# A change to a kernel

A Trainium2 kernel in raw Bass. Each change is traced through the code before it is run; then its result is given, and at the end why.

## The inputs

The reference program's inputs, by name, type and shape:

~~~text
x: float32 [128, 64, 128]
ctx_1024: float32 [128, 64, 128]
mask_BxS2_if0: int32 [128, 64]
mask_1x1xSxS2_if1: int32 [1, 1, 64, 64]
L0_attn_Wq: float32 [128, 128]
L0_attn_bq: float32 [128]
L0_attn_Wk: float32 [128, 128]
L0_attn_bk: float32 [128]
L0_attn_Wv: float32 [128, 128]
L0_attn_bv: float32 [128]
L0_attn_dist_emb: float32 [255, 8]
L0_attn_Wo: float32 [128, 128]
L0_attn_bo: float32 [128]
L0_attn_ln_gamma: float32 [128]
L0_attn_ln_beta: float32 [128]
L0_xattn_Wk: float32 [128, 128]
L0_xattn_bk: float32 [128]
L0_xattn_Wv: float32 [128, 128]
L0_xattn_bv: float32 [128]
L0_xattn_Wq: float32 [128, 128]
L0_xattn_bq: float32 [128]
L0_xattn_Woff: float32 [80, 128]
L0_xattn_boff: float32 [80]
L0_xattn_Wo: float32 [128, 128]
L0_xattn_bo: float32 [128]
L0_ffn_w1: float32 [8, 128, 64]
L0_ffn_b1: float32 [8, 64]
L0_ffn_w2: float32 [8, 64, 128]
L0_ffn_b2: float32 [8, 128]
L0_ffn_centroids: float32 [8, 128]
L0_ffn_w_route: float32 [8, 128]
L1_attn_Wq: float32 [256, 128]
L1_attn_Wkv_down: float32 [64, 128]
L1_attn_Wk_up: float32 [256, 64]
L1_attn_Wv_up: float32 [256, 64]
L1_attn_Wo: float32 [128, 256]
L1_xattn_Wq: float32 [128, 128]
L1_xattn_bq: float32 [128]
L1_xattn_Wk: float32 [128, 128]
L1_xattn_bk: float32 [128]
L1_xattn_Wv: float32 [128, 128]
L1_xattn_bv: float32 [128]
L1_xattn_Wo: float32 [128, 128]
L1_xattn_bo: float32 [128]
L1_ffn_gate_W: float32 [128, 8]
L1_ffn_gate_b: float32 [8]
L1_ffn_expert_W: float32 [8, 128, 128]
L1_ffn_expert_b: float32 [8, 128]
~~~

## The kernel

This version passes the check below. Parts that the changes do not touch are left out, as marked.

~~~python
from contextlib import ExitStack
import concourse.bass as bass
from concourse import mybir
F32 = mybir.dt.float32
F16 = mybir.dt.float16
BF16 = mybir.dt.bfloat16
I32 = mybir.dt.int32
ALU = mybir.AluOpType
ACT = mybir.ActivationFunctionType
AX = mybir.AxisListType.X
# ... lines 11 to 17 stand in the diff
NK = 5
HP = H16 // 2
NS = HP * NK * 2
LAT = 64
E = 8
# ... lines 23 to 25 left out
NEG = -1e9 * float(D8) ** 0.5
EPS_LN = 1e-5
QT = 4
M_SLOTS = 4
UNITS = 512
# ... lines 31 to 43 stand in the diff
    "f1_xT": 1, "f1_shifted": 1, "f1_exp": 1, "f1_p": 1, "f1_rank": 1,
})
# ... lines 46 to 48 left out
def psum_plan():
# ... lines 50 to 55 left out
                before = list(d)[len(d) - n] if len(d) >= n else None
                d[(name, g)] = (len(d) % n, len(d) // n, before)
# ... lines 58 to 65 stand in the diff
        f"{_l}_A": [("M", f"{_l}_xT")],
        f"{_l}_B": [("M", f"{_l}_qk"), ("M", f"{_l}_v")],
# ... lines 68 to 74 left out
STAGE_USES.update({
    "g0_A": [("M", "g0_xT")],
# ... lines 77 to 84 stand in the diff
    "f0_B": [("M", "f0_lg"), ("M", "f0_h")],
    "f0_C": [("M", "f0_gT")],
# ... lines 87 to 104 stand in the diff
    READ_BY[f"g0_s{_n}"] = ("g0_sampled", _n + 1)
def spread(ap, axis, n):
    u = ap.unsqueeze(axis)
    shape = list(u.shape)
    shape[axis] = n
    return u.broadcast_to(shape)
def decoder_kernel(nc, A, out):
    tok = lambda a: a.rearrange("b s d -> (b s) d").rearrange("(t p) d -> t p d", p=P)
    x_t, ctx_t, out_t = tok(A["x"]), tok(A["ctx"]), tok(out)
    rel = nc.dram_tensor("rel_scores", [B, S, H16, S], F32, kind="Internal").ap()
    rel_t = rel.rearrange("b l h r -> (b l) (h r)").rearrange("(t p) n -> t p n", p=P)
    with ExitStack() as ctx:
        def sb(name, shape, dt=F32, c=ctx):
            return c.enter_context(nc.sbuf_tensor(name, shape, dt))
        def sem(name):
            return ctx.enter_context(nc.semaphore(name))
        psS = ctx.enter_context(nc.psum_tensor("psS", [P, 2, 2 * UNITS], F32))
        psM = ctx.enter_context(nc.psum_tensor("psM", [P, M_SLOTS, UNITS], F32))
        loaded_weights = sem("loaded_weights")
        prepared = sem("prepared")
        x4_loaded = sem("x4_loaded")
        rel_stored = sem("rel_stored")
        tiles_loaded = sem("tiles_loaded")
        out_stored = sem("out_stored")
        sig = {n: sem(n) for n in SIGNALS}
# ... lines 130 to 135 stand in the diff
        for name, a in A.items():
            if name in ("x", "ctx") or name.startswith("rel_") or name.startswith("bc_"):
                continue
            W[name] = sb("w_" + name, list(a.shape), a.dtype)
        for name, a in A.items():
            if name.startswith("bc_"):
                W[name] = sb("w_" + name, [P, a.shape[-1]])
        c_normT = sb("c_normT", [P, 2 * E])
# ... lines 144 to 152 stand in the diff
        with ExitStack() as c0:
            cn = sb("cn", [E, P], c=c0)
# ... lines 155 to 159 left out
            m2 = sb("m2", [P, S], I32, c=c0)
            with nc.Block() as block:
# ... lines 162 to 179 left out
                def _(dve):
                    steps = [0]
                    def link(ins):
                        steps[0] += 1
                        ins.then_inc(dve_step, 1)
                        dve.wait_ge(dve_step, steps[0])
# ... lines 186 to 194 stand in the diff
                    for p in range(2):
                        dve.tensor_scalar(lsel[:, p, :], W["seq_of_tile"][:, p * TILES:(p + 1) * TILES], lrow[:, 1:2],
                                          None, ALU.mult).then_inc(prepared, 1)
                    link(dve.tensor_tensor(cn2[:, :], W["centroids"][:, :], W["centroids"][:, :], ALU.mult))
                    dve.tensor_reduce(css[:, 0:1], cn2[:, :], AX, ALU.add).then_inc(prepared, 1)
# ... lines 200 to 225 left out
        with ExitStack() as c1:
# ... lines 227 to 259 left out
            with ExitStack() as c2:
# ... lines 261 to 268 left out
                with nc.Fori(0, HP // 2) as it:
                    with nc.Block() as block:
# ... lines 271 to 319 left out
                        def _(sp):
                            for j in range(2):
                                for c in range(NCH // 2):
                                    sp.wait_ge(q_free, j * NCH + 2 * c + 2)
# ... lines 324 to 327 left out
        plan = psum_plan()
        def gs(name, shape, dt=F32):
# ... lines 330 to 378 stand in the diff
            if isinstance(who, tuple):
                after(pe, who[0], g, who[1])
            else:
                after(pe, who, g)
        def fullM(eng, name, g):
            s, n, _ = plan["M"][(name, g)]
            eng.wait_ge(m_full[s], n + 1)
            return psM[:, s, :]
        def takeM(pe, name, g):
            s, _, before = plan["M"][(name, g)]
            if before:
                await_reader(pe, before)
            return psM[:, s, :], m_full[s]
# ... lines 392 to 406 left out
        with nc.Block() as block:
# ... lines 408 to 424 left out
                    pool.memset(table[g][:], 0.0).then_inc(pool_step, 1)
            @block.sync
# ... lines 427 to 433 stand in the diff
            with nc.Block() as block:
# ... lines 435 to 443 stand in the diff
                        sp.dma_start(out_t[bass.ds(it * G + g, 1)].rearrange("o p d -> (o p) d"), x_out[g][:, :]).then_inc(
                            out_stored, 16)
                @block.tensor
                def _(pe):
                    def transpose_x(l, g):
# ... lines 449 to 455 stand in the diff
                            mm = pe.transpose(ps[:, P:2 * P], c_in[g][:, :], ident[:, :])
                        mm.then_inc(full, 1)
# ... lines 458 to 532 left out
                    def sample_inputs(g):
# ... lines 534 to 539 left out
                        for b in range(2):
                            for e in range(2):
                                for p in range(2):
                                    mm = pe.matmul(dst[S * p:S * p + S, b, e, :, :], cT[g][:, b * S + e:(b + 1) * S + e],
                                                   W["g0_wkv"][:, p * P:(p + 1) * P], start=True, stop=True)
                        mm.then_inc(full, 1)
                    def offsets(g):
                        after(pe, "g0_qT", g)
                        ps, full = takeM(pe, "g0_off", g)
                        pe.matmul(ps[:, 0:NS], qk_sb[g][:, 0, :], W["g0_woff"][:, :], start=True, stop=True).then_inc(full, 1)
                    def transpose_idx(g):
                        after(pe, "g0_idx", g)
                        ps, full = takeM(pe, "g0_idxT", g)
# ... lines 553 to 572 stand in the diff
                                    for part in range(3):
# ... lines 574 to 580 stand in the diff
                        after(pe, "f0_xT", g)
                        ps, full = takeM(pe, "f0_lg", g)
                        pe.matmul(ps[:, 0:2 * E], xT[g][:, :], c_normT[:, :], start=True, stop=True).then_inc(full, 1)
                        ps, full = takeM(pe, "f0_h", g)
                        for c in range(4):
                            mm = pe.matmul(ps[:, c * P:(c + 1) * P], W["f0_w1"][:, c * P:(c + 1) * P], xT[g][:, :],
# ... lines 587 to 592 left out
                    def spread_gates(g):
                        after(pe, "f0_gatesT", g)
                        ps, full = takeM(pe, "f0_gb", g)
                        for c in range(4):
                            mm = pe.matmul(ps[:, c * P:(c + 1) * P], W["expert_rows"][:, c * P:(c + 1) * P],
                                           latT[g][0:E, :], start=True, stop=True)
                        mm.then_inc(full, 1)
                    def experts_out(g):
                        after(pe, "f0_gated", g)
                        ps, full = takeM(pe, "f0_o", g)
                        for c in range(4):
# ... lines 604 to 622 stand in the diff
                            if stage in run:
                                run[stage](g)
# ... lines 625 to 634 left out
                def _(act):
                    def copy_xT(l, g):
# ... lines 637 to 639 left out
                        if l == "a0":
                            ins = act.copy(cT[g][:, 0:P], ps[:, P:2 * P])
                            ins.then_inc(sig["a0_cT"], 1)
                            after(act, "a0_cT", g)
                    def copy_qk(l, g):
                        ps = fullM(act, f"{l}_qk", g)
                        if l == "a1":
# ... lines 647 to 654 stand in the diff
                        n = heads_of[l][0] * S
                        after(act, f"{l}_shifted", g)
                        act.activation(probs[g][:, 0:n], probs[g][:, 0:n], ACT.Exp,
                                       scale=R32 if l == "a1" else R8).then_inc(sig[f"{l}_probs"], 1)
# ... lines 659 to 664 stand in the diff
                        act.copy(attT[g][:, 0:n, :].rearrange("p c q -> p (c q)"), ps[:, 0:n * P]).then_inc(sig[f"{l}_ctxT"], 1)
                    def latent(g):
                        ps = fullM(act, "a1_lat", g)
                        act.copy(latT[g][:, :], ps[0:LAT, 0:P]).then_inc(sig["a1_latent"], 1)
                    def high_parts(g):
                        after(act, "g0_kv", g)
                        act.copy(kvc[g][:, 0, :], kv[g][:, :]).then_inc(sig["g0_hi"], 1)
                        after(act, "g0_rest", g)
                        act.copy(kvc[g][:, 1, :], kv[g][:, :]).then_inc(sig["g0_mid"], 1)
                    def hats(g):
                        after(act, "g0_dist", g)
                        act.activation(dist[g][:, :, :], dist[g][:, :, :], ACT.Abs).then_inc(sig["g0_hat"], 1)
# ... lines 677 to 690 stand in the diff
                    def sample_exp(g):
                        after(act, "g0_shifted", g)
                        act.activation(small[g][:, 1, :], small[g][:, 1, :], ACT.Exp, scale=0.5 * R8).then_inc(sig["g0_probs"], 1)
                    def logits(g):
                        ps = fullM(act, "f0_lg", g)
                        act.copy(small[g][:, 2, 0:2 * E], ps[:, 0:2 * E]).then_inc(sig["f0_logits"], 1)
                        ps = fullM(act, "f0_h", g)
                        for c in range(4):
                            act.activation(hT[g][:, c * P:(c + 1) * P], ps[:, c * P:(c + 1) * P], ACT.Gelu,
                                           bias=W["f0_b1"][:, c:c + 1]).then_inc(sig["f0_h"], 1)
                    def gate_exp(g):
                        after(act, "f0_shifted", g)
                        act.activation(small[g][:, 1, 0:E], small[g][:, 1, 0:E], ACT.Exp).then_inc(sig["f0_exp"], 1)
# ... lines 704 to 714 stand in the diff
                        if stage == "g0_G":
# ... lines 716 to 731 left out
                def _(dve):
                    steps = [0]
                    def link(ins):
                        steps[0] += 1
                        ins.then_inc(dve_step, 1)
                        dve.wait_ge(dve_step, steps[0])
                    def bc(name, n=D):
                        return W["bc_" + name][:, 0:n]
                    def values(l, g):
# ... lines 741 to 744 left out
                        for p in range(2):
                            r = slice(S * p, S * p + S)
                            src = ps[r, 0:2 * n * d].rearrange("p (b n d) -> p b n d", b=2, n=n)
                            if l == "a1":
                                ins = dve.tensor_copy(v[r, :, :, p, 0:d], src)
                            else:
                                bias = spread(W[f"bc_{l}_bv"][r, :].rearrange("p (n d) -> p n d", n=n), 1, 2)
                                ins = dve.tensor_tensor(v[r, :, :, p, 0:d], src, bias, ALU.add)
                            ins.then_inc(sig[f"{l}_v"], 1)
                    def shift(l, g):
                        heads = heads_of[l][0]
                        n = heads * S
                        ps = fullS(dve, f"{l}_scores", g)
                        pr = probs[g][:, 0:n]
# ... lines 759 to 783 stand in the diff
                        o = ps[:, 0:heads * (d + 1)].rearrange("p (h d) -> p h d", h=heads)
                        link(dve.reciprocal(rmax[g][:, 0:heads].unsqueeze(2), o[:, :, d:d + 1]))
                        dve.tensor_tensor(att[g][:, 0:heads * d].rearrange("p (h d) -> p h d", h=heads), o[:, :, 0:d],
                                          spread(rmax[g][:, 0:heads], 2, d), ALU.mult).then_inc(sig[f"{l}_ctx"], 1)
# ... lines 788 to 792 left out
                    def residual(l, g):
                        ps = fullM(dve, f"{l}_o", g)
                        add = x_of[l][g][:, :] if l in ("a1", "f0") else xb[g][:, :]
                        if l in ("a0", "g0", "a2"):
                            after(dve, f"{l}_xb", g)
                        dve.tensor_tensor(hbuf[g][:, :], ps[:, 0:D], add, ALU.add).then_inc(sig[f"{l}_added"], 1)
                        after(dve, f"{l}_added", g)
                        if l == "a0":
                            link(norm("a0i", g, hbuf[g][:, :], None))
                            link(dve.tensor_tensor(hbuf[g][:, :], hbuf[g][:, :], bc("a0_gamma"), ALU.mult))
                            link(dve.tensor_tensor(hbuf[g][:, :], hbuf[g][:, :], bc("a0_beta"), ALU.add))
                            link(dve.tensor_tensor(hbuf[g][:, :], hbuf[g][:, :], x_in[g][:, :], ALU.add))
                        norm(l, g, x_to[l][g][:, :], None).then_inc(sig[f"{l}_x"], 1)
                        after(dve, f"{l}_x", g)
# ... lines 807 to 813 left out
                    def split_parts(g):
# ... lines 815 to 818 left out
                        for p in range(2):
                            r = slice(S * p, S * p + S)
                            for part in range(3):
                                dve.tensor_copy(table[g][r, part, p, :], kvc[g][r, part, :]).then_inc(sig["g0_table"], 1)
                    def positions(g):
# ... lines 824 to 834 stand in the diff
                        for e in range(2):
# ... lines 836 to 896 left out
                    def mixture(g):
                        ps = fullM(dve, "f1_gs", g)
                        lg = small[g][:, 2, :]
# ... lines 900 to 903 left out
                        dve.tensor_scalar(small[g][:, 1, 0:E], lg[:, 0:E], lg[:, 8:9], None, ALU.subtract).then_inc(sig["f1_shifted"], 1)
                    def mixture_gates(g):
                        lg = small[g][:, 2, :]
                        after(dve, "f1_exp", g)
# ... lines 908 to 914 stand in the diff
                        link(dve.tensor_scalar(lg[:, 24:32], lg[:, 24:32], 2.0, None, ALU.is_lt))
                        link(dve.tensor_scalar(lg[:, 32:40], lg[:, 16:24], 0.1, None, ALU.max))
# ... lines 917 to 935 stand in the diff
                            for g in range(G):
                                sampled_attention(g)
# ... lines 938 to 944 stand in the diff
                        for g in range(G):
# ... lines 946 to 953 stand in the diff
                    def link(ins):
# ... lines 955 to 971 stand in the diff
                        pool.tensor_tensor(xb[g][:, :], x_of[l][g][:, :], W[f"bc_{l}_bo"][:, :], ALU.add).then_inc(sig[f"{l}_xb"], 1)
# ... lines 973 to 1006 left out
                        pool.tensor_tensor(idx[g][:, :, 40:80], i0, i0, ALU.mult).then_inc(sig["g0_idx"], 1)
                        link(pool.tensor_tensor(dist[g][:, 0, :], w[2], w[1], ALU.subtract))
                        pool.tensor_scalar(dist[g][:, 1, :], dist[g][:, 0, :], -1.0, None, ALU.add).then_inc(sig["g0_dist"], 1)
                    def ranks_of(g):
# ... lines 1011 to 1021 left out
                        pool.tensor_tensor(r3, r3, e3, ALU.add).then_inc(sig["f1_rank"], 1)
                    def norm_of_x(g):
                        after(pool, "f0_sq", g)
                        pool.tensor_tensor(rstd[g][:, 1:2], rstd[g][:, 0:1], mhalf[:, :], ALU.pow).then_inc(sig["f0_rnorm"], 1)
                    for stage in STAGES:
# ... lines 1027 to 1034 stand in the diff
                            elif stage == "g0_C":
                                sampling_index(g)
# ... lines 1037 to 1041 left out
                                ranks_of(g)
                    for g in range(G):
# ... lines 1044 to 1050 stand in the diff
    c = np.ascontiguousarray
    p = np.arange(P)
# ... lines 1053 to 1117 left out
    a["mask_ss"] = c(i["mask_1x1xSxS2_if1"].reshape(S, S))
# ... lines 1119 to 1126 stand in the diff
    a["head16"] = (p[:, None] // D8 == np.arange(H16)[None]).astype(f)
    a["within4"] = (p[:, None] // D8 % 4 == np.arange(4)[None]).astype(f)
# ... lines 1129 to 1144 left out
~~~

## The check

Each version is built for the chip and then run in the instruction-level simulator with its race detector on. The run must end, and the outputs must be finite and agree with the reference within bounds. A version can fail by a data race, a semaphore race, a deadlock, NaN or inf, wrong values, a read of memory that it has not written, or a refusal by the build. The simulator fills memory that was never written with NaN and refuses most reads of bytes that still belong to an earlier tile. The race detector takes semaphore waits and drains, with what follows from them, as order. Queue order serves between TensorE's matmuls and transposes, except in the row-tile case below; on another engine it does not order a compute instruction's write after an earlier compute instruction's read, whatever the distance. It also counts as data races, when nothing orders them, two engines on one PSUM bank and 32-partition quadrant, reads included; two matmuls from different row tiles of one tiling mode into one bank and quadrant; and two Pool instructions in which different Q7 cores both read or both write the same 16 partitions, the cores being counted from each operand's start partition. A wait on an engine's compute instruction covers its earlier compute instructions. Most reads of SBUF or PSUM bytes last written under another tensor's name are refused, padding included.

## Change 1, to the kernel above

~~~diff
--- before.py
+++ after.py
@@ -11,7 +11,7 @@
 B, S, D = 128, 64, 128
 P = 128
 TILES = B * S // P
-G = 2
+G = 4
 TURNS = TILES // G
 H16, D8 = 16, 8
 H8, D32 = 8, 32
@@ -31,13 +31,14 @@
 SIGNALS = {}
 for _l in ("a0", "a1", "a2"):
     SIGNALS.update({
-        f"{_l}_xT": 1, f"{_l}_qk": 2, f"{_l}_masked": 8, f"{_l}_v": 2, f"{_l}_shifted": 1, f"{_l}_probs": 1,
+        f"{_l}_xT": 1, f"{_l}_qk": 2 if _l == "a1" else 5, f"{_l}_masked": 8 if _l == "a1" else 4, f"{_l}_v": 2, f"{_l}_shifted": 1, f"{_l}_probs": 1,
         f"{_l}_probsT0": 1, f"{_l}_probsT1": 1, f"{_l}_ctx": 1, f"{_l}_ctxT": 1, f"{_l}_xb": 1, f"{_l}_added": 1,
     })
 SIGNALS.update({
     "a0_cT": 1, "a1_latent": 1, "a0_x": 1, "a1_x": 1, "a2_x": 1, "g0_x": 1, "f0_x": 1, "f1_x": 1,
     "g0_xT": 1, "g0_qT": 1, "g0_qtok": 1, "g0_pos": 1, "g0_kv": 1, "g0_hi": 1, "g0_rest": 1, "g0_mid": 1,
-    "g0_table": 6, "g0_dist": 1, "g0_idx": 2, "g0_idxT": 1, "g0_hat": 1, "g0_onehotA": 6, "g0_onehotV": 4, "g0_added": 1, "f0_added": 1, "a0_summed": 1, "a2_where": 1, "f1_scored": 1, "f1_mixed": 1, "g0_sampled": 8,
+    "g0_table": 6, "g0_dist": 1, "g0_idx": 2, "g0_idxT": 1, "g0_hat": 1, "g0_onehotA": 7, "g0_onehotV": 3, "g0_added": 1, "f0_added": 1, "a0_summed": 1, "a2_where": 1, "f1_scored": 1, "f1_mixed": 1,
+    "f1_gates": 1, "f1_gatesT": 1, "f1_biased": 1, "g0_sampled": 8,
     "g0_shifted": 1, "g0_probs": 1, "g0_ctx": 1, "g0_ctxT": 1, "g0_xb": 1,
     "f0_xT": 1, "f0_sq": 1, "f0_rnorm": 1, "f0_logits": 1, "f0_h": 4, "f0_shifted": 1, "f0_exp": 1,
     "f0_gates": 1, "f0_gatesT": 1, "f0_gated": 1,
@@ -58,8 +59,8 @@
     return plan
 def attention_stages(l):
     return [f"{l}_A", f"{l}_B", f"{l}_C", f"{l}_D", f"{l}_E", f"{l}_F", f"{l}_G"]
-STAGES = (attention_stages("a0") + [f"g0_{n}" for n in "ABCDEFGH"] + [f"f0_{n}" for n in "ABCDE"]
-          + ["a1_A", "a1_L"] + attention_stages("a1")[1:] + attention_stages("a2") + ["f1_A", "f1_B"])
+STAGES = (attention_stages("a0") + [f"g0_{n}" for n in ("A", "B", "C", "D", "E0", "F0", "E1", "F1", "G", "H")] + [f"f0_{n}" for n in "ABCDE"]
+          + ["a1_A", "a1_L"] + attention_stages("a1")[1:] + attention_stages("a2") + ["f1_A", "f1_B", "f1_C", "f1_D"])
 STAGE_USES = {}
 for _l in ("a0", "a1", "a2"):
     STAGE_USES.update({
@@ -77,8 +78,10 @@
     "g0_B": [("M", "g0_q"), ("M", "g0_kv")],
     "g0_C": [("M", "g0_off")],
     "g0_D": [("M", "g0_idxT")],
-    "g0_E": [("M", f"g0_eq{n}") for n in range(10)],
-    "g0_F": [("M", f"g0_s{n}") for n in range(HP)],
+    "g0_E0": [("M", f"g0_eq{n}") for n in range(5)],
+    "g0_F0": [("M", f"g0_s{n}") for n in range(HP // 2)],
+    "g0_E1": [("M", f"g0_eq{n}") for n in range(5, 10)],
+    "g0_F1": [("M", f"g0_s{n}") for n in range(HP // 2, HP)],
     "g0_G": [("M", "g0_cT")],
     "g0_H": [("M", "g0_o")],
     "f0_A": [("M", "f0_xT")],
@@ -87,18 +90,21 @@
     "f0_D": [("M", "f0_gb")],
     "f0_E": [("M", "f0_o")],
     "f1_A": [("M", "f1_xT")],
-    "f1_B": [("M", "f1_gs"), ("S", "f1_y")],
+    "f1_B": [("M", "f1_gs")],
+    "f1_C": [("S", "f1_y"), ("M", "f1_gT")],
+    "f1_D": [("M", "f1_b")],
 })
-READ_BY = {"a0_scores": "a0_summed", "a1_scores": "a1_shifted", "a2_scores": "a2_where", "a1_lat": "a1_latent",
+READ_BY = {"a0_scores": "a0_summed", "a1_scores": "a1_shifted", "a2_scores": "a2_shifted", "a1_lat": "a1_latent",
            "g0_xT": "g0_xT", "g0_q": "g0_qtok", "g0_kv": "g0_kv", "g0_off": "g0_pos", "g0_idxT": "g0_idxT",
            "f0_xT": "f0_xT", "f0_lg": "f0_logits", "f0_h": "f0_h", "f0_gT": "f0_gatesT", "f0_gb": "f0_gated",
-           "f1_xT": "f1_xT", "f1_gs": "f1_scored", "f1_y": "f1_mixed", "a0_xT": "a0_cT", "a1_xT": "a1_xT", "a2_xT": "a2_xT"}
+           "f1_xT": "f1_xT", "f1_gs": "f1_scored", "f1_y": "f1_mixed", "f1_gT": "f1_gatesT", "f1_b": "f1_biased", "a0_xT": "a0_cT", "a1_xT": "a1_xT", "a2_xT": "a2_xT"}
 for _l in ("a0", "a1", "a2"):
     READ_BY.update({f"{_l}_qk": f"{_l}_qk", f"{_l}_v": f"{_l}_v", f"{_l}_pT0": f"{_l}_probsT0", f"{_l}_pT1": f"{_l}_probsT1",
                     f"{_l}_pv": f"{_l}_ctx"})
 for _l in ("a0", "g0", "f0", "a1", "a2"):
     READ_BY.update({f"{_l}_cT": f"{_l}_ctxT", f"{_l}_o": f"{_l}_added"})
-ONEHOT_BY = "AVAVAAVAVA"
+ONEHOT_BY = "AVAVAAVAAA"
+IN_FIRST_HALF = {"g0_sampled": 4, "g0_onehotA": ONEHOT_BY[:5].count("A"), "g0_onehotV": ONEHOT_BY[:5].count("V")}
 for _n in range(10):
     READ_BY[f"g0_eq{_n}"] = (f"g0_onehot{ONEHOT_BY[_n]}", ONEHOT_BY[:_n + 1].count(ONEHOT_BY[_n]))
 for _n in range(HP):
@@ -130,6 +136,7 @@
         m_full = [sem(f"m_full{i}") for i in range(M_SLOTS)]
         s_full = [sem(f"s_full{i}") for i in range(2)]
         dve_step = sem("dve_step")
+        rel_loaded = [sem(f"rel_loaded{g}") for g in range(G)]
         pool_step = sem("pool_step")
         turn_sems = range(sig[next(iter(SIGNALS))].num, pool_step.num + 1)
         W = {}
@@ -144,9 +151,10 @@
         lens = sb("lens", [P, TILES])
         lens_inv = sb("lens_inv", [P, TILES])
         lens_pos = sb("lens_pos", [P, TILES])
-        mask01 = sb("mask01", [P, S])
-        maskneg = sb("maskneg", [P, S])
+        masked = sb("masked", [P, S], I32)
+        negs = sb("negs", [P, 1])
         mhalf = sb("mhalf", [P, 1])
+        bqm = {l: sb(f"{l}_bqm", [P, 4]) for l in ("a0", "a2")}
         emb = sb("emb", [P, 2, WIN])
         n_loads = 2 + len(W) + sum(1 for n in W if n.startswith("bc_") and A[n].shape[0] == 2) + 1
         ident = W["ident"]
@@ -186,9 +194,11 @@
                     dve.wait_ge(loaded_weights, 16 * n_loads)
                     link(dve.memset(mhalf[:, :], -0.5))
                     link(dve.tensor_tensor(W["bc_off"][:, :], W["bc_off"][:, :], W["bc_ref"][:, :], ALU.add))
+                    for l in ("a0", "a2"):
+                        link(dve.tensor_scalar(bqm[l][:, :], W["group4"][:, :], W[f"{l}_bq"][:, 0:1], None, ALU.mult))
                     link(dve.tensor_copy(m2[0:S, :], W["mask_ss"][:, :]))
-                    link(dve.tensor_scalar(mask01[:, :], m2[:, :], 0.0, None, ALU.not_equal))
-                    link(dve.tensor_scalar(maskneg[:, :], mask01[:, :], -1.0, -NEG, ALU.add, ALU.mult))
+                    link(dve.tensor_scalar(masked[:, :], m2[:, :], 0.0, None, ALU.is_equal))
+                    link(dve.memset(negs[:, :], NEG))
                     link(dve.tensor_scalar(maskf[:, :], W["mask_bs"][:, :], -1.0, 1.0, ALU.mult, ALU.add))
                     link(dve.tensor_reduce(lrow[:, 0:1], maskf[:, :], AX, ALU.add))
                     link(dve.tensor_scalar(lrow[:, 1:2], lrow[:, 0:1], -1.0, None, ALU.add))
@@ -330,49 +340,54 @@
             return [sb(f"{name}{g}", shape, dt) for g in range(G)]
         x_in = gs("x_in", [P, D])
         c_in = gs("c_in", [P, D])
-        rel_in = gs("rel_in", [P, H16 * S])
+        wide = gs("wide", [P, 2560])
+        mid = gs("mid", [P, 1536])
+        low = gs("low", [P, 1280])
         xT = gs("xT", [P, P])
         cT = gs("cT", [P, P + 1])
         x_a, x_b = gs("x_a", [P, D]), gs("x_b", [P, D])
         xb = gs("xb", [P, D])
-        qk_sb = gs("qk_sb", [P, 4, P])
-        qm = gs("qm", [P, 4, P])
-        kbd = gs("kbd", [P, 2, 2, 4, S])
+        qk_sb = [w[:, 2048:2560].rearrange("p (c q) -> p c q", c=4) for w in wide]
+        qm = [w[:, 1024:1536].rearrange("p (c q) -> p c q", c=4) for w in mid]
+        kbd = [w[:, 0:1024].rearrange("p (t b h r) -> p t b h r", t=2, b=2, h=4) for w in mid]
         v16 = gs("v16", [P, 2, HP, 2, D8 + 1])
         v32 = gs("v32", [P, 2, H8 // 2, 2, D32 + 1])
-        probs = gs("probs", [P, H16 * S])
-        probsT = gs("probsT", [P, HP, P])
+        probs = [w[:, 0:1024] for w in wide]
+        probsT = [w[:, 1024:2048].rearrange("p (n q) -> p n q", n=HP) for w in wide]
         rmax = gs("rmax", [P, H16])
-        att = gs("att", [P, 2 * P])
-        attT = gs("attT", [P, 2, P])
+        mix = gs("mix", [P, 4 * P])
+        att = [w[:, 0:2 * P] for w in mix]
+        attT = [w[:, 2 * P:4 * P].rearrange("p (c q) -> p c q", c=2) for w in mix]
         latT = gs("latT", [LAT, P])
         hbuf = gs("hbuf", [P, D])
         stat = gs("stat", [P, 6])
         mv = gs("mv", [P, 2])
         rstd = gs("rstd", [P, 2])
         x_out = gs("x_out", [P, D])
-        q_tok = gs("q_tok", [P, P])
-        pos = gs("pos", [P, NS])
-        posi = gs("posi", [P, NS], I32)
-        pw = gs("pw", [P, 4, NS])
+        q_tok = hbuf
+        pw = [w[:, 0:4 * NS].rearrange("p (i n) -> p i n", i=4) for w in mix]
+        pos = [w[:, 4 * NS:5 * NS] for w in mix]
+        posi = [w[:, 5 * NS:6 * NS].bitcast(I32) for w in mix]
         dist = gs("dist", [P, 2, NS])
         hat = gs("hat", [P, HP * NK, 2, 2])
         idx = gs("idx", [P, 2, 81])
         idxT = gs("idxT", [81, 2, P], F16)
-        onehot = gs("onehot", [P, HP * NK, P], BF16)
-        kv = gs("kv", [P, UNITS])
-        kvc = gs("kvc", [P, 3, UNITS], BF16)
+        onehot = [w[:, :].bitcast(BF16).rearrange("p (n q) -> p n q", q=P) for w in low]
+        kv = [w[:, 0:UNITS] for w in low]
+        kvc = [w[:, UNITS:1280].bitcast(BF16).rearrange("p (c n) -> p c n", c=3) for w in low]
         table = gs("table", [P, 3, 2, UNITS], BF16)
         small = gs("small", [P, 3, NS])
-        hT = gs("hT", [P, UNITS])
-        bigp = gs("bigp", [P, NS * 2 * D8])
-        wts = gs("wts", [P, 2 * NS])
-        ranks = gs("ranks", [P, E * E])
+        hT = [w[:, 2048:2560] for w in wide]
+        bigp = [w[:, 0:1280] for w in mid]
+        wts = [w[:, 0:2 * NS] for w in low]
+        ranks = [w[:, 2 * NS:2 * NS + E * E] for w in mix]
         lc = gs("lc", [P, 3])
-        samp = gs("samp", [P, HP * NK * 2, 32])
+        samp = [w[:, :].rearrange("p (n w) -> p n w", w=32) for w in wide]
         def after(eng, name, g, k=None):
             per = SIGNALS[name]
-            eng.wait_ge(sig[name], g * per + (per if k is None else k))
+            k = per if k is None else k
+            first = IN_FIRST_HALF.get(name, per)
+            eng.wait_ge(sig[name], g * first + k if k <= first else G * first + g * (per - first) + k - first)
         def await_reader(pe, use):
             name, g = use
             who = READ_BY[name]
@@ -427,7 +442,7 @@
             def _(sp):
                 sp.wait_ge(rel_stored, all_rel)
                 for g in range(G):
-                    for dst, src in ((x_in, x_t), (c_in, ctx_t), (rel_in, rel_t)):
+                    for dst, src in ((x_in, x_t), (c_in, ctx_t)):
                         sp.dma_start(dst[g][:, :], src[g]).then_inc(tiles_loaded, 16)
         nc.all_engine_barrier(sems_to_clear=turn_sems)
         with nc.Fori(0, TURNS) as it:
@@ -435,9 +450,12 @@
                 @block.sync
                 def _(sp):
                     for g in range(G):
+                        sp.dma_start(probs[g], rel_t[bass.ds(it * G + g, 1)].rearrange("o p d -> (o p) d")).then_inc(
+                            rel_loaded[g], 16)
+                    for g in range(G):
                         after(sp, "a0_x", g)
                         nt = ((it + 1) % TURNS) * G + g
-                        for dst, src in ((x_in, x_t), (c_in, ctx_t), (rel_in, rel_t)):
+                        for dst, src in ((x_in, x_t), (c_in, ctx_t)):
                             sp.dma_start(dst[g][:, :], src[bass.ds(nt, 1)].rearrange("o p d -> (o p) d")).then_inc(tiles_loaded, 16)
                     for g in range(G):
                         after(sp, "out_x", g)
@@ -449,7 +467,7 @@
                         if l in x_ready:
                             after(pe, x_ready[l], g)
                         elif g == 0:
-                            pe.wait_ge(tiles_loaded, (it + 1) * (16 * 3 * G))
+                            pe.wait_ge(tiles_loaded, (it + 1) * (16 * 2 * G))
                         ps, full = takeM(pe, f"{l}_xT", g)
                         mm = pe.transpose(ps[:, 0:P], x_of[l][g][:, :], ident[:, :])
                         if l == "a0":
@@ -553,20 +571,21 @@
                         for c in range(2):
                             mm = pe.transpose(ps[0:81, c * P:(c + 1) * P], idx[g][:, c, :], ident[:, :])
                         mm.then_inc(full, 1)
-                    def spread_idx(g):
+                    def spread_idx(g, hf):
                         after(pe, "g0_idxT", g)
-                        for u in range(10):
+                        for u in range(5 * hf, 5 * hf + 5):
                             ps, full = takeM(pe, f"g0_eq{u}", g)
                             for i in range(4):
                                 half, n = divmod(4 * u + i, 20)
                                 mm = pe.matmul(ps[:, i * P:(i + 1) * P], W["spread"][:, n * P:(n + 1) * P],
                                                idxT[g][:, half, :], start=True, stop=True)
                             mm.then_inc(full, 1)
-                    def sample(g):
+                    def sample(g, hf):
                         after(pe, "g0_table", g)
-                        after(pe, "g0_onehotA", g)
-                        after(pe, "g0_onehotV", g)
-                        for n in range(HP):
+                        upto = 5 * hf + 5
+                        after(pe, "g0_onehotA", g, ONEHOT_BY[:upto].count("A"))
+                        after(pe, "g0_onehotV", g, ONEHOT_BY[:upto].count("V"))
+                        for n in range(4 * hf, 4 * hf + 4):
                             ps, full = takeM(pe, f"g0_s{n}", g)
                             for b in range(2):
                                 for k in range(NK):
@@ -574,7 +593,7 @@
                                         rhs = table[g][:, part, :, (b * HP + n) * 32:(b * HP + n + 1) * 32].rearrange(
                                             "p h (w d) -> p w h d", d=D8)
                                         mm = pe.matmul(ps[b * S:(b + 1) * S, k * 64:(k + 1) * 64],
-                                                       onehot[g][:, n * NK + k, b * S:(b + 1) * S], rhs,
+                                                       onehot[g][:, (n - 4 * hf) * NK + k, b * S:(b + 1) * S], rhs,
                                                        start=(part == 0), stop=(part == 2))
                             mm.then_inc(full, 1)
                     def router(g):
@@ -604,19 +623,30 @@
                             pe.matmul(ps[:, 0:D], hT[g][:, c * P:(c + 1) * P], W["f0_w2"][:, c * D:(c + 1) * D],
                                       start=(c == 0), stop=False)
                         pe.matmul(ps[:, 0:D], latT[g][0:E, :], W["f0_b2"][:, :], start=False, stop=True).then_inc(full, 1)
-                    def experts1(g):
+                    def scores1(g):
                         after(pe, "f1_xT", g)
                         ps, full = takeM(pe, "f1_gs", g)
                         pe.matmul(ps[:, 0:E], xT[g][:, :], W["f1_gw"][:, :], start=True, stop=True).then_inc(full, 1)
+                    def expert_outputs(g):
                         ps, full = takeS(pe, "f1_y", g)
                         for c in range(2):
                             o = ps[:, c * UNITS:(c + 1) * UNITS]
-                            pe.matmul(o, xT[g][:, :], W["f1_w"][:, c * UNITS:(c + 1) * UNITS], start=True, stop=False)
-                            mm = pe.matmul(o, W["ones_row"][:, :], W["f1_b"][:, c * UNITS:(c + 1) * UNITS], start=False, stop=True)
+                            mm = pe.matmul(o, xT[g][:, :], W["f1_w"][:, c * UNITS:(c + 1) * UNITS], start=True, stop=True)
                         mm.then_inc(full, 1)
-                    run = {"g0_B": sample_inputs, "g0_C": offsets, "g0_D": transpose_idx, "g0_E": spread_idx, "g0_F": sample,
+                    def transpose_gates1(g):
+                        after(pe, "f1_gates", g)
+                        ps, full = takeM(pe, "f1_gT", g)
+                        pe.transpose(ps[0:E, 0:P], small[g][:, 0, 0:E], ident[:, :]).then_inc(full, 1)
+                    def expert_bias(g):
+                        after(pe, "f1_gatesT", g)
+                        ps, full = takeM(pe, "f1_b", g)
+                        pe.matmul(ps[:, 0:D], latT[g][0:E, :], W["f1_b"][:, :], start=True, stop=True).then_inc(full, 1)
+                    run = {"g0_B": sample_inputs, "g0_C": offsets, "g0_D": transpose_idx,
+                           "g0_E0": lambda g: spread_idx(g, 0), "g0_F0": lambda g: sample(g, 0),
+                           "g0_E1": lambda g: spread_idx(g, 1), "g0_F1": lambda g: sample(g, 1),
                            "f0_B": router, "f0_C": transpose_gates, "f0_D": spread_gates, "f0_E": experts_out,
-                           "a1_L": latent, "f1_B": experts1}
+                           "a1_L": latent, "f1_B": scores1,
+                           "f1_C": lambda g: (expert_outputs(g), transpose_gates1(g)), "f1_D": expert_bias}
                     for stage in STAGES:
                         l, s = stage.split("_")
                         for g in range(G):
@@ -647,8 +677,9 @@
                             act.copy(qk_sb[g][:, 0:2, :].rearrange("p c q -> p (c q)"), ps[:, 0:2 * P]).then_inc(sig["a1_qk"], 1)
                             act.copy(qk_sb[g][:, 2:4, :].rearrange("p c q -> p (c q)"), ps[:, 2 * P:4 * P]).then_inc(sig["a1_qk"], 1)
                         else:
-                            act.activation(qk_sb[g][:, 0, :], ps[:, 0:P], ACT.Identity,
-                                           bias=W[f"{l}_bq"][:, 0:1]).then_inc(sig[f"{l}_qk"], 1)
+                            for c in range(4):
+                                act.activation(qm[g][:, c, :], ps[:, 0:P], ACT.Identity, bias=bqm[l][:, c:c + 1],
+                                               scale=W["group4"][:, c:c + 1]).then_inc(sig[f"{l}_qk"], 1)
                             act.activation(qk_sb[g][:, 1, :], ps[:, P:2 * P], ACT.Identity,
                                            bias=W[f"{l}_bk"][:, 0:1]).then_inc(sig[f"{l}_qk"], 1)
                     def exponential(l, g):
@@ -659,6 +690,9 @@
                     def copy_probsT(l, g):
                         ps = fullM(act, f"{l}_pT0", g)
                         act.copy(probsT[g][:, 0:4, :].rearrange("p n q -> p (n q)"), ps).then_inc(sig[f"{l}_probsT0"], 1)
+                        if l != "a1":
+                            ps = fullM(act, f"{l}_pT1", g)
+                            act.copy(probsT[g][:, 4:8, :].rearrange("p n q -> p (n q)"), ps).then_inc(sig[f"{l}_probsT1"], 1)
                     def copy_ctxT(l, g):
                         ps = fullM(act, f"{l}_cT", g)
                         n = 2 if l == "a1" else 1
@@ -677,14 +711,15 @@
                     def idxT_copy(g):
                         ps = fullM(act, "g0_idxT", g)
                         act.copy(idxT[g][:, :, :].rearrange("p c q -> p (c q)"), ps[0:81, 0:2 * P]).then_inc(sig["g0_idxT"], 1)
-                    def onehots(g):
-                        for u in range(10):
+                    def onehots(g, hf):
+                        after(act, "g0_table", g)
+                        for u in range(5 * hf, 5 * hf + 5):
                             if ONEHOT_BY[u] == "A":
                                 ps = fullM(act, f"g0_eq{u}", g)
-                                act.activation(onehot[g][:, 4 * u:4 * u + 4, :].rearrange("p n q -> p (n q)"), ps,
+                                act.activation(onehot[g][:, 4 * u - 20 * hf:4 * u - 20 * hf + 4, :].rearrange("p n q -> p (n q)"), ps,
                                                ACT.Relu).then_inc(sig["g0_onehotA"], 1)
-                    def copy_samples(g):
-                        for n in range(HP):
+                    def copy_samples(g, hf):
+                        for n in range(4 * hf, 4 * hf + 4):
                             ps = fullM(act, f"g0_s{n}", g)
                             act.copy(samp[g][:, n * 10:(n + 1) * 10, :].rearrange("p n w -> p (n w)"), ps[:, 0:NK * 64]).then_inc(
                                 sig["g0_sampled"], 1)
@@ -704,11 +739,15 @@
                     def gatesT(g):
                         ps = fullM(act, "f0_gT", g)
                         act.copy(latT[g][0:E, :], ps[0:E, 0:P]).then_inc(sig["f0_gatesT"], 1)
+                    def gatesT1(g):
+                        ps = fullM(act, "f1_gT", g)
+                        act.copy(latT[g][0:E, :], ps[0:E, 0:P]).then_inc(sig["f1_gatesT"], 1)
                     def gate1_exp(g):
                         after(act, "f1_shifted", g)
                         act.activation(small[g][:, 1, 0:E], small[g][:, 1, 0:E], ACT.Exp).then_inc(sig["f1_exp"], 1)
-                    run = {"g0_B": [high_parts], "g0_C": [hats], "g0_D": [idxT_copy], "g0_E": [onehots],
-                           "g0_F": [copy_samples], "f0_B": [logits], "f0_C": [gatesT], "a1_L": [latent], "f1_B": [gate1_exp],
+                    run = {"g0_B": [high_parts], "g0_C": [hats], "g0_D": [idxT_copy], "g0_E0": [lambda g: onehots(g, 0)],
+                           "g0_F0": [lambda g: copy_samples(g, 0)], "g0_E1": [lambda g: onehots(g, 1)],
+                           "g0_F1": [lambda g: copy_samples(g, 1)], "f1_C": [gatesT1], "f1_D": [], "f0_B": [logits], "f0_C": [gatesT], "a1_L": [latent], "f1_B": [gate1_exp],
                            "f0_D": [], "f0_E": [], "g0_H": []}
                     for stage in STAGES:
                         l, s = stage.split("_")
@@ -759,25 +798,26 @@
                         pr3 = pr.rearrange("p (h r) -> p h r", r=S)
                         src = ps[:, 0:n]
                         if l == "a0":
-                            dve.tensor_tensor(pr, src, rel_in[g][:, :], ALU.add).then_inc(sig["a0_summed"], 1)
+                            dve.wait_ge(rel_loaded[g], 16)
+                            dve.tensor_tensor(pr, src, pr, ALU.add).then_inc(sig["a0_summed"], 1)
                             after(dve, "a0_summed", g)
                             src = pr
                         if l == "a2":
-                            m = spread(mask01[:, :], 1, heads)
-                            mn = spread(maskneg[:, :], 1, heads)
-                            dve.tensor_tensor(pr3, src.rearrange("p (h r) -> p h r", r=S), m, ALU.mult).then_inc(sig["a2_where"], 1)
+                            dve.copy_predicated(src.rearrange("p (h r) -> p h r", r=S), spread(masked[:, :], 1, heads),
+                                                spread(negs[:, 0:1].broadcast_to([P, heads]), 2, S)).then_inc(sig["a2_where"], 1)
                             after(dve, "a2_where", g)
-                            link(dve.tensor_tensor(pr3, pr3, mn, ALU.add))
-                            src = pr
                         link(dve.tensor_reduce(rmax[g][:, 0:heads], src.rearrange("p (h r) -> p h r", r=S), AX, ALU.max))
                         dve.tensor_tensor(pr3, src.rearrange("p (h r) -> p h r", r=S),
                                           spread(rmax[g][:, 0:heads], 2, S),
                                           ALU.subtract).then_inc(sig[f"{l}_shifted"], 1)
-                    def copy_probsT(l, g):
-                        if l != "a1":
-                            ps = fullM(dve, f"{l}_pT1", g)
-                            dve.tensor_copy(probsT[g][:, 4:8, :], ps.rearrange("p (n q) -> p n q", n=4)).then_inc(
-                                sig[f"{l}_probsT1"], 1)
+                    def masks(l, g):
+                        after(dve, f"{l}_qk", g)
+                        for t in range(2 if l == "a1" else 1):
+                            src = qk_sb[g][:, 2 + t if l == "a1" else 1, :].rearrange("p (b r) -> p b r", b=2)
+                            m = W["group4"] if l == "a1" else W["within4"]
+                            for c in range(4):
+                                dve.tensor_scalar(kbd[g][:, t, :, c, :], src, m[:, c:c + 1], None,
+                                                  ALU.mult).then_inc(sig[f"{l}_masked"], 1)
                     def normalise(l, g):
                         heads, d = heads_of[l]
                         ps = fullM(dve, f"{l}_pv", g)
@@ -824,11 +864,13 @@
                         ps = fullM(dve, "g0_off", g)
                         dve.scalar_tensor_tensor(out=pos[g][:, :], in0=ps[:, 0:NS], scalar=W["query_pos"][:, 0:1],
                                                  in1=bc("off", NS), op0=ALU.add, op1=ALU.add).then_inc(sig["g0_pos"], 1)
-                    def onehots(g):
-                        for u in range(10):
+                    def onehots(g, hf):
+                        if hf:
+                            after(dve, "g0_sampled", g, 4)
+                        for u in range(5 * hf, 5 * hf + 5):
                             if ONEHOT_BY[u] == "V":
                                 ps = fullM(dve, f"g0_eq{u}", g)
-                                dve.tensor_scalar(onehot[g][:, 4 * u:4 * u + 4, :].rearrange("p n q -> p (n q)"), ps, 0.0,
+                                dve.tensor_scalar(onehot[g][:, 4 * u - 20 * hf:4 * u - 20 * hf + 4, :].rearrange("p n q -> p (n q)"), ps, 0.0,
                                                   None, ALU.max).then_inc(sig["g0_onehotV"], 1)
                     def hat_weights(g):
                         after(dve, "g0_hat", g)
@@ -908,7 +950,7 @@
                         link(dve.tensor_reduce(lg[:, 9:10], small[g][:, 1, 0:E], AX, ALU.add))
                         link(dve.reciprocal(lg[:, 10:11], lg[:, 9:10]))
                         dve.tensor_scalar(lg[:, 16:24], small[g][:, 1, 0:E], lg[:, 10:11], None, ALU.mult).then_inc(sig["f1_p"], 1)
-                    def mixture_out(g):
+                    def mixture_weights(g):
                         lg = small[g][:, 2, :]
                         after(dve, "f1_rank", g)
                         link(dve.tensor_reduce(lg[:, 24:32], ranks[g][:, :].rearrange("p (a b) -> p a b", a=E), AX, ALU.add))
@@ -917,19 +959,27 @@
                         link(dve.tensor_tensor(lg[:, 32:40], lg[:, 32:40], lg[:, 24:32], ALU.mult))
                         link(dve.tensor_reduce(lg[:, 11:12], lg[:, 32:40], AX, ALU.add))
                         link(dve.reciprocal(lg[:, 12:13], lg[:, 11:12]))
-                        link(dve.tensor_scalar(lg[:, 40:48], lg[:, 32:40], lg[:, 12:13], 0.5, ALU.mult, ALU.mult))
+                        dve.tensor_scalar(small[g][:, 0, 0:E], lg[:, 32:40], lg[:, 12:13], 0.5, ALU.mult,
+                                          ALU.mult).then_inc(sig["f1_gates"], 1)
+                    def mixture_out(g):
+                        after(dve, "f1_gates", g)
                         ps = fullS(dve, "f1_y", g)
                         dve.tensor_tensor(probs[g][:, :].rearrange("p (e f) -> p e f", e=E), ps.rearrange("p (e f) -> p e f", e=E),
-                                          spread(lg[:, 40:48], 2, D), ALU.mult).then_inc(sig["f1_mixed"], 1)
+                                          spread(small[g][:, 0, 0:E], 2, D), ALU.mult).then_inc(sig["f1_mixed"], 1)
                         after(dve, "f1_mixed", g)
                         link(dve.tensor_reduce(att[g][:, 0:D], probs[g][:, :].rearrange("p (e f) -> p f e", e=E), AX, ALU.add))
                         link(dve.tensor_tensor(hbuf[g][:, :], att[g][:, 0:D], x_a[g][:, :], ALU.add))
+                    def finish(g):
+                        ps = fullM(dve, "f1_b", g)
+                        dve.tensor_tensor(hbuf[g][:, :], ps[:, 0:D], hbuf[g][:, :], ALU.add).then_inc(sig["f1_biased"], 1)
+                        after(dve, "f1_biased", g)
                         ins = norm("f1", g, x_out[g][:, :], None)
                         ins.then_inc(sig["out_x"], 1)
-                    run = {"g0_B": [sample_inputs, split_parts], "g0_C": [positions], "g0_D": [hat_weights], "g0_E": [onehots],
-                           "g0_F": [], "g0_G": [], "g0_H": [lambda g: residual("g0", g)],
+                    run = {"g0_B": [sample_inputs, split_parts], "g0_C": [positions], "g0_D": [hat_weights], "g0_E0": [lambda g: onehots(g, 0)],
+                           "g0_F0": [], "g0_E1": [lambda g: onehots(g, 1)], "g0_F1": [], "g0_G": [], "g0_H": [lambda g: residual("g0", g)],
                            "f0_A": [squares], "f0_B": [route], "f0_C": [], "f0_D": [gate_hidden], "f0_E": [lambda g: residual("f0", g)],
-                           "a1_L": [], "f1_B": []}
+                           "a1_L": [], "f1_B": [],
+                           "f1_C": [mixture_out], "f1_D": [finish]}
                     for stage in STAGES:
                         l, s = stage.split("_")
                         if stage == "g0_G":
@@ -938,7 +988,7 @@
                             continue
                         if stage == "f1_B":
                             dve.wait_ge(out_stored, it * (16 * G) + 1)
-                            for f in (mixture, mixture_gates, mixture_out):
+                            for f in (mixture, mixture_gates, mixture_weights):
                                 for g in range(G):
                                     f(g)
                             continue
@@ -946,8 +996,10 @@
                             if stage in run:
                                 for f in run[stage]:
                                     f(g)
-                            elif s in "BCDEG":
-                                {"B": values, "C": shift, "D": copy_probsT, "E": normalise, "G": residual}[s](l, g)
+                            elif s in "BCEG":
+                                if s == "B":
+                                    masks(l, g)
+                                {"B": values, "C": shift, "E": normalise, "G": residual}[s](l, g)
                 @block.gpsimd
                 def _(pool):
                     steps = [0]
@@ -955,17 +1007,6 @@
                         steps[0] += 1
                         ins.then_inc(pool_step, 1)
                         pool.wait_ge(pool_step, steps[0])
-                    def masks(l, g):
-                        after(pool, f"{l}_qk", g)
-                        for c in range(4 if l != "a1" else 0):
-                            pool.tensor_scalar(qm[g][:, c, :], qk_sb[g][:, 0, :], W["group4"][:, c:c + 1], None,
-                                               ALU.mult).then_inc(sig[f"{l}_masked"], 1)
-                        for t in range(2 if l == "a1" else 1):
-                            src = qk_sb[g][:, 2 + t if l == "a1" else 1, :].rearrange("p (b r) -> p b r", b=2)
-                            m = W["group4"] if l == "a1" else W["within4"]
-                            for c in range(4):
-                                pool.tensor_scalar(kbd[g][:, t, :, c, :], src, m[:, c:c + 1], None,
-                                                   ALU.mult).then_inc(sig[f"{l}_masked"], 1)
                     def bias_residual(l, g):
                         if l in x_ready:
                             after(pool, x_ready[l], g)
@@ -1027,8 +1068,9 @@
                         l, s = stage.split("_")
                         for g in range(G):
                             if l in ("a0", "a1", "a2") and s == "B":
-                                masks(l, g)
                                 if l != "a1":
+                                    if l == "a0":
+                                        after(pool, "a0_xT", g)
                                     bias_residual(l, g)
                             elif stage == "g0_B":
                                 bias_residual("g0", g)
@@ -1044,7 +1086,7 @@
                         rsqrt("f1", g, EPS_LN)
             nc.all_engine_barrier(sems_to_clear=turn_sems)
         nc.sync.wait_ge(out_stored, 16 * TILES + 1)
-        nc.sync.wait_ge(tiles_loaded, 16 * 3 * G * (TURNS + 1))
+        nc.sync.wait_ge(tiles_loaded, 16 * 2 * G * (TURNS + 1))
 def _layout(i):
     import numpy as np
     f = np.float32
@@ -1119,8 +1161,7 @@
     a["f1_gw"] = i["L1_ffn_gate_W"]
     a["bc_f1_gb"] = i["L1_ffn_gate_b"][None]
     a["f1_w"] = c(i["L1_ffn_expert_W"].transpose(1, 0, 2).reshape(D, E * D))
-    a["f1_b"] = i["L1_ffn_expert_b"].reshape(1, E * D)
-    a["ones_row"] = np.ones((1, P), f)
+    a["f1_b"] = i["L1_ffn_expert_b"]
     e = np.arange(E)
     a["bc_lower"] = (e[None, :] < e[:, None]).reshape(1, E * E).astype(f)
     a["ident"] = np.eye(P, dtype=f)
~~~

### Trace

Step 1, the hunks in order.
- G goes 2 to 4, so TURNS = 16.
- SIGNALS: a0/a2 `qk` becomes 5 and `masked` 4; `g0_onehotA` 7, `g0_onehotV` 3; `f1_gates`, `f1_gatesT`, `f1_biased` are new.
- STAGES and STAGE_USES split g0_E/F into halves and f1_B into B, C, D. READ_BY, ONEHOT_BY and IN_FIRST_HALF follow.
- `rel_loaded[g]` is made between `dve_step` and `pool_step`.
- `masked` (I32) and `negs` replace the mask floats; `bqm` is new.
- `rel_in` goes. `wide`, `mid`, `low`, `mix` carry views; `q_tok` is `hbuf`; `after` has a two-part formula.
- SP loads rel scores into `probs`; tile counts use 2, not 3.
- PE: `spread_idx`, `sample` in halves, f1 in three stages.
- ACT: four `qm` activations, both probsT copies, half onehots, `gatesT1`.
- DVE: `masks` arrives, `copy_predicated` on PSUM, `mixture_weights`, `finish`.
- Pool: `masks` leaves, an `a0_xT` wait arrives. `f1_b` becomes [E, D].

Step 2, space. The views' hosts take 10240 + 6144 + 5120 + 2048 = 23552 bytes per g. The other printed `gs` buffers add 18048, giving 41600, or 166400 for four. The old set was 76672 per g, 153344 for two. Growth is 13056 bytes, less 3584 for `f1_b`, 512 for `ones_row`, and near nothing for the masks. The full sum needs shapes in left-out lines; about 46 KB of the 208 KiB remains for weights. No overflow can be shown.

Step 3, view extents. `wide`: probs 0:1024, probsT 1024:2048, qk_sb/hT 2048:2560; samp is 80*32 = 2560. `mid`: kbd 1024, qm to 1536, bigp 1280. `low`: kv 512, kvc 768 words = 1536 bf16 = 3*512; onehot 2560 bf16 = 20*128. `mix`: NS = 80, pw 320, pos to 400, posi to 480, ranks 160:224. All fit, and aliases share one tensor name.

Step 4, `after` in halves. `g0_sampled`: per 8, first 4. ACT adds 4 for each g in F0 (16), then 4 each in F1. For g=2, k=4 gives 12; k=8 gives 16+8+4 = 28, ACT's count after F1 of g=2. Tile 3 ends at 32. "AVAVAAVAAA" has A 3+4 = 7 and V 2+1 = 3, as declared. For g=0, eq9 is A count 7: 12+0+7-3 = 16, correct.

Step 5, does onehot overwrite kv/kvc still being read? ACT waits `after(act, "g0_table", g)`. DVE's table copies read kvc and DVE later writes onehot, where queue order is no help. The DVE write waits on `fullM(... g0_eq1)`. PE's eq follows `g0_idxT`, which follows PE after `g0_idx`; the index work starts from `g0_pos`, issued by DVE after the table copies. The pool's wait on pos is in left-out lines, but its data needs it. Covered.

Step 6, does the second onehot half overwrite bytes PE is sampling? Slot `4*u - 20*hf` for u=5 is 0 again. ACT has run `copy_samples(g, 0)` for every g, with waits on s0..s3 full, before E1. DVE has `after(dve, "g0_sampled", g, 4)`. PE reads `(n - 4*hf)*NK + k`: n=4 gives 0..4, n=7 gives 15..19. Right tiles, ordered.

Step 7, samp over wide. ACT writes samp in F0. PE read qk_sb in g0_C and probsT in a0, both before the s0 matmul ACT waits for. hT later overwrites samp's tail: f0_h follows x from g0's residual, after DVE read samp. Closed by that chain.

Step 8, rel load. SP writes `probs[g]` at turn start; the last reader was DVE mixture_out before the barrier. DVE does `dve.wait_ge(rel_loaded[g], 16)`: one DMA per semaphore, 16 exactly. The semaphore lies in `turn_sems` and its only increment has been waited for before the clear. DRAM rel is complete by `sp.wait_ge(rel_stored, all_rel)`. The Trainium skill's page on DMA says the full 16 means the data landed.

Step 9, tiles_loaded. The preload makes 8 DMAs = 128, and PE waits (0+1)*128. Each turn adds 128; the final wait is 128*17. It balances.

Step 10, masks moved. ACT computes group4*psum + bq*group4, the former product. Five increments; DVE waits for 5, writes kbd four times, increments `masked` four times. PE's wait on `masked` therefore covers qm also. In a1: 2 increments and 8 masks. A kbd write over bigp in a1 follows `a1_qk`, which follows DVE's own f0_x, so the earlier bigp reads are covered.

Step 11, removed pool waits. The old `a0_qk` wait protected x_in. Its replacement `after(pool, "a0_xT", g)` follows PE's wait on tiles_loaded. In a2, `bias_residual` waits x_ready; xb's last reader, DVE in g0, precedes a1_x. No wait is lost.

Step 12, copy_predicated. out is a PSUM [P,16,64] view, fp32, so the 4-byte write rule holds; mask is I32 [P,16,64] by spread, data is negs at partition 0. Both inputs are in SBUF in one quadrant. `masked` is 1 where m2 == 0, where the old form gave NEG. DVE then waits `a2_where` before reading. READ_BY is now `a2_shifted`, after the last PSUM read. The pair of S banks is touched by no other engine meanwhile. Whether the builder has a further rule for this instruction, the Trainium skill does not say.

Step 13, probsT1 on ACT: both copies in PE's order pT0, pT1; DVE's D stage is dropped through `"BCEG"`. `a0_probsT1` still rises once per g.

Step 14, mix reuse. pos (DVE, g0_C) overlaps attT, whose reader PE finished before DVE's a0 residual. pw is used by the pool up to dist; att is written in g0_G after `g0_hat`, which follows dist. q_tok in hbuf is written after a0_x was waited for, and g0's residual follows the sampled context. Left-out readers of wts cannot be checked.

Step 15, f1. M uses run gs(0..3), gT(0..3), b(0..3): each takes the slot of the same g's previous use, with readers f1_scored, then f1_gatesT. S: f1_y g=2 awaits f1_mixed g=0, which needs f1_gates (done in DVE's f1_B) and y of g=0. Could PE block DVE? DVE finishes f1_B needing from PE only f1_gs, issued before any C. No cycle. Bias: [8,P] gates, with the 0.5, times [8,128] f1_b, equal to the former weighted bias. hbuf is linked before `finish` updates it. x_out writes follow the out_stored wait in f1_B.

Step 16, weighing. Every traced alias has an ordering line. The riskiest new access is the onehot half reuse, closed by `after(dve, "g0_sampled", g, 4)` and ACT's own sample copies. The remaining doubts are the SBUF total, the left-out wts accesses and the builder's view of predicated copy into PSUM. The forecast is a pass.

Verdict before the run: it passes the check (chance of passing: 77 in 100).

### Result

The version passed the check.

## Why change 1 passed

A near version deadlocked:

~~~text
DeadlockException: Deadlock detected!
simulate(): machine quiescent with 42 timeline(s) still parked — deadlock:
  core 0 I-3324: parked on SemWait { wait: SyncWait { sync_type: semaphore, id: 170, ant_name: Some("f1_mixed"), wait_mode: sem_ge_imm, wait_value: Some(1), wait_reg: None }, receive_overhead_ns: 29 }
  core 0 I-3797: parked on SemWait { wait: SyncWait { sync_type: semaphore, id: 191, ant_name: Some("f1_shifted"), wait_mode: sem_ge_imm, wait_value: Some(4), wait_reg: None }, receive_overhead_ns: 8 }
[cut]
~~~

From that version to this one:

~~~diff
--- before.py
+++ after.py
@@ -91,6 +91,6 @@
     "f0_E": [("M", "f0_o")],
     "f1_A": [("M", "f1_xT")],
-    "f1_B": [("M", "f1_gs"), ("S", "f1_y")],
-    "f1_C": [("M", "f1_gT")],
+    "f1_B": [("M", "f1_gs")],
+    "f1_C": [("S", "f1_y"), ("M", "f1_gT")],
     "f1_D": [("M", "f1_b")],
 })
@@ -624,8 +624,9 @@
                                       start=(c == 0), stop=False)
                         pe.matmul(ps[:, 0:D], latT[g][0:E, :], W["f0_b2"][:, :], start=False, stop=True).then_inc(full, 1)
-                    def experts1(g):
+                    def scores1(g):
                         after(pe, "f1_xT", g)
                         ps, full = takeM(pe, "f1_gs", g)
                         pe.matmul(ps[:, 0:E], xT[g][:, :], W["f1_gw"][:, :], start=True, stop=True).then_inc(full, 1)
+                    def expert_outputs(g):
                         ps, full = takeS(pe, "f1_y", g)
                         for c in range(2):
@@ -645,6 +646,6 @@
                            "g0_E1": lambda g: spread_idx(g, 1), "g0_F1": lambda g: sample(g, 1),
                            "f0_B": router, "f0_C": transpose_gates, "f0_D": spread_gates, "f0_E": experts_out,
-                           "a1_L": latent, "f1_B": experts1,
-                           "f1_C": transpose_gates1, "f1_D": expert_bias}
+                           "a1_L": latent, "f1_B": scores1,
+                           "f1_C": lambda g: (expert_outputs(g), transpose_gates1(g)), "f1_D": expert_bias}
                     for stage in STAGES:
                         l, s = stage.split("_")
~~~

The tightest place is the end of the turn at `G = 4`. `f1_y` has two S slots, so `takeS(pe, "f1_y", g)` for g=2 waits for `f1_mixed` of g=0.

In the near version, `experts1` issued `f1_gs` and `f1_y` together in `f1_B`. PE did g=0 and g=1, issued `f1_gs` for g=2, then stopped at `f1_y` for g=2. The message shows `f1_mixed` with `wait_value: Some(1)`, likely this PE wait. `f1_gs` of g=3 was never issued, so DVE stayed in `mixture(3)`. ACT's `gate1_exp(3)` needs `f1_shifted` at 4, the other printed wait. `f1_mixed` rises only in `mixture_out`, which DVE runs in `f1_C`, after `f1_B`. That closes the cycle.

Here `"f1_B": scores1` issues all four `f1_gs` first, and `"f1_C": lambda g: (expert_outputs(g), transpose_gates1(g))` issues `f1_y` afterwards. DVE can finish `f1_B`, and `mixture_out(0)` then frees the slot for g=2. `STAGE_USES` moves `("S", "f1_y")` to `f1_C`, so the plan agrees with the code. The deciding rule comes from the code: in-order streams, two slots and the reader wait. The message confirms it.

The trace in hindsight. The forecast was right. Step 15 decided it: `f1_y` g=2 awaits `f1_mixed` g=0, while DVE needs from PE in `f1_B` only `f1_gs`, issued before any `f1_C` work. Step 16 named the onehot half reuse as riskiest; the near run broke at the S slots that step 15 closed.



Steps 5, 7 and 14 rested partly on left-out lines: the pool's wait for `g0_pos`, and the readers of `samp` and `wts`. Step 11 relied on `x_ready`, which is not printed. The pass settles these for the checker, as it does the SBUF total open in step 2 and the builder's acceptance of `copy_predicated` into PSUM in step 12. It settles none of the orderings for the chip (not run there).

To carry over. When the number of tiles per turn grows past the PSUM slots of a use, walk PE to the first slot wait and check that its releasing instruction needs nothing PE issues later. Here the releasing engine first handled every tile of the earlier stage, so all that stage's matmuls had to precede the wait.
